# Start-up of a hand-synchronised transformer-layer kernel: bulk loads moved to the ScalarE queue, first item's key split moved to VectorE, first item's stacks loaded in halves

A Trainium2 kernel in raw Bass, reviewed for correctness before it was run.

## The reference

~~~python
import numpy as np
import jax
import jax.numpy as jnp
def _softmax(x, axis=-1):
    return jax.nn.softmax(x, axis=axis)
def _gelu(x):
    return jax.nn.gelu(x, approximate=True)
def _silu(x):
    return jax.nn.silu(x)
def _sigmoid(x):
    return jax.nn.sigmoid(x)
def _layernorm(x, axis=-1, eps=1e-05):
    m = jnp.mean(x, axis=axis, keepdims=True)
    v = jnp.var(x, axis=axis, keepdims=True)
    return (x - m) / jnp.sqrt(v + eps)
def _scatter_add(tgt, idx, src, axis=0):
    return tgt.at[idx].add(src)
def _segment_sum(src, seg, n):
    return jax.ops.segment_sum(src, seg, n)
kernel_name = 'mk_hybrid_d1_jaxref_r8_54b01c'
def setup_inputs(seed: int=0):
    np.random.seed(seed)
    _w = jnp.asarray
    def _L0_attn_a_setup():
        import jax, jax.numpy as jnp
        import numpy as np
        B, T, D, H = (4, 256, 128, 16)
        HD = D // H
        ROPE_BASE = 10000.0
        def rotate_half(x):
            x1 = x[..., ::2]
            x2 = x[..., 1::2]
            return jnp.stack((-x2, x1), axis=-1).reshape(x.shape)
        def rope_tables(seq_len, dim, dtype=jnp.float32):
            inv = 1.0 / ROPE_BASE ** (jnp.arange(0, dim, 2, dtype=jnp.float32) / dim)
            t = jnp.arange(seq_len, dtype=jnp.float32)
            freqs = jnp.einsum('i,j->ij', t, inv)
            emb = jnp.concatenate((freqs, freqs), axis=-1)
            return (jnp.cos(emb).astype(dtype)[None, None], jnp.sin(emb).astype(dtype)[None, None])
        key = jax.random.key(seed)
        ks = jax.random.split(key, 9)
        s = 0.02
        return {'x': jax.random.normal(ks[0], (B, T, D), jnp.float32), 'Wq': jax.random.normal(ks[1], (D, D), jnp.float32) * s, 'bq': jnp.zeros((D,), jnp.float32), 'Wk': jax.random.normal(ks[2], (D, D), jnp.float32) * s, 'bk': jnp.zeros((D,), jnp.float32), 'Wv': jax.random.normal(ks[3], (D, D), jnp.float32) * s, 'bv': jnp.zeros((D,), jnp.float32), 'Wo': jax.random.normal(ks[4], (D, D), jnp.float32) * s, 'bo': jnp.zeros((D,), jnp.float32)}
    _L0_attn_a_in = _L0_attn_a_setup()
    def _L0_attn_b_setup():
        import jax, jax.numpy as jnp
        import numpy as np
        import math
        N_HEAD = 16
        def sparsemax_lastdim(z):
            z_sorted = jnp.flip(jnp.sort(z, axis=-1), axis=-1)
            cs = jnp.cumsum(z_sorted, axis=-1)
            d = z.shape[-1]
            rho = jnp.arange(1, d + 1, dtype=z.dtype)
            support = 1.0 + rho * z_sorted > cs
            k = jnp.maximum(jnp.sum(support, axis=-1, keepdims=True), 1)
            cs_k = jnp.take_along_axis(cs, k - 1, axis=-1)
            tau = (cs_k - 1.0) / k.astype(z.dtype)
            return jnp.maximum(z - tau, 0.0)
        key = jax.random.key(seed)
        k1, k2, k3, k4, k5 = jax.random.split(key, 5)
        B, T, C = (2, 256, 128)
        x = jax.random.normal(k1, (B, T, C), dtype=jnp.float32)
        w_attn = jax.random.normal(k2, (C, 3 * C), dtype=jnp.float32) * (1.0 / math.sqrt(C))
        b_attn = jax.random.normal(k3, (3 * C,), dtype=jnp.float32) * 0.02
        w_proj = jax.random.normal(k4, (C, C), dtype=jnp.float32) * (1.0 / math.sqrt(C))
        b_proj = jax.random.normal(k5, (C,), dtype=jnp.float32) * 0.02
        return {'x': x, 'w_attn': w_attn, 'b_attn': b_attn, 'w_proj': w_proj, 'b_proj': b_proj}
    _L0_attn_b_in = _L0_attn_b_setup()
    def _L0_ffn_setup():
        import jax, jax.numpy as jnp
        import numpy as np
        DIM = 128
        HIDDEN = 384
        SCALE = 1.0 / 127.0
        def _dequant(w_int, dtype):
            return w_int.astype(dtype) * jnp.asarray(SCALE, dtype)
        key = jax.random.key(seed)
        k_x, k_g, k_u, k_d = jax.random.split(key, 4)
        x = jax.random.normal(k_x, (4, 256, DIM), dtype=jnp.float32)
        w_gate = jax.random.randint(k_g, (HIDDEN, DIM), -127, 128, dtype=jnp.int32)
        w_up = jax.random.randint(k_u, (HIDDEN, DIM), -127, 128, dtype=jnp.int32)
        w_down = jax.random.randint(k_d, (DIM, HIDDEN), -127, 128, dtype=jnp.int32)
        return {'x': x, 'w_gate': w_gate, 'w_up': w_up, 'w_down': w_down}
    _L0_ffn_in = _L0_ffn_setup()
    _d = {'L0_attn_a_x': _L0_attn_a_in['x'], 'L0_attn_a_Wq': _L0_attn_a_in['Wq'], 'L0_attn_a_bq': _L0_attn_a_in['bq'], 'L0_attn_a_Wk': _L0_attn_a_in['Wk'], 'L0_attn_a_bk': _L0_attn_a_in['bk'], 'L0_attn_a_Wv': _L0_attn_a_in['Wv'], 'L0_attn_a_bv': _L0_attn_a_in['bv'], 'L0_attn_a_Wo': _L0_attn_a_in['Wo'], 'L0_attn_a_bo': _L0_attn_a_in['bo'], 'L0_attn_b_w_attn': _L0_attn_b_in['w_attn'], 'L0_attn_b_b_attn': _L0_attn_b_in['b_attn'], 'L0_attn_b_w_proj': _L0_attn_b_in['w_proj'], 'L0_attn_b_b_proj': _L0_attn_b_in['b_proj'], 'L0_ffn_w_gate': _L0_ffn_in['w_gate'], 'L0_ffn_w_up': _L0_ffn_in['w_up'], 'L0_ffn_w_down': _L0_ffn_in['w_down']}
    _x0 = _d['L0_attn_a_x']
    _d['L0_attn_a_x'] = jax.random.normal(jax.random.fold_in(jax.random.key(seed), 1), (16, 256, 128), dtype=_x0.dtype)
    del _x0
    return _d
def reference(L0_attn_a_x, L0_attn_a_Wq, L0_attn_a_bq, L0_attn_a_Wk, L0_attn_a_bk, L0_attn_a_Wv, L0_attn_a_bv, L0_attn_a_Wo, L0_attn_a_bo, L0_attn_b_w_attn, L0_attn_b_b_attn, L0_attn_b_w_proj, L0_attn_b_b_proj, L0_ffn_w_gate, L0_ffn_w_up, L0_ffn_w_down):
    def _L0_attn_a_ref(x, Wq, bq, Wk, bk, Wv, bv, Wo, bo):
        import jax, jax.numpy as jnp
        import numpy as np
        B, T, D, H = (4, 256, 128, 16)
        HD = D // H
        ROPE_BASE = 10000.0
        def rotate_half(x):
            x1 = x[..., ::2]
            x2 = x[..., 1::2]
            return jnp.stack((-x2, x1), axis=-1).reshape(x.shape)
        def rope_tables(seq_len, dim, dtype=jnp.float32):
            inv = 1.0 / ROPE_BASE ** (jnp.arange(0, dim, 2, dtype=jnp.float32) / dim)
            t = jnp.arange(seq_len, dtype=jnp.float32)
            freqs = jnp.einsum('i,j->ij', t, inv)
            emb = jnp.concatenate((freqs, freqs), axis=-1)
            return (jnp.cos(emb).astype(dtype)[None, None], jnp.sin(emb).astype(dtype)[None, None])
        b, t, d = x.shape
        def proj(W, bias):
            return (x @ W.T + bias).reshape(b, t, H, HD).transpose(0, 2, 1, 3)
        q, k, v = (proj(Wq, bq), proj(Wk, bk), proj(Wv, bv))
        cos, sin = rope_tables(t, HD, x.dtype)
        q = q * cos + rotate_half(q) * sin
        k = k * cos + rotate_half(k) * sin
        scale = 1.0 / jnp.sqrt(jnp.asarray(HD, x.dtype))
        attn = jnp.einsum('bhqd,bhkd->bhqk', q, k) * scale
        attn = jax.nn.softmax(attn, axis=-1)
        out = jnp.einsum('bhqk,bhkd->bhqd', attn, v)
        out = out.transpose(0, 2, 1, 3).reshape(b, t, d)
        return out @ Wo.T + bo
    def _L0_attn_b_ref(x, w_attn, b_attn, w_proj, b_proj):
        import jax, jax.numpy as jnp
        import numpy as np
        import math
        N_HEAD = 16
        def sparsemax_lastdim(z):
            z_sorted = jnp.flip(jnp.sort(z, axis=-1), axis=-1)
            cs = jnp.cumsum(z_sorted, axis=-1)
            d = z.shape[-1]
            rho = jnp.arange(1, d + 1, dtype=z.dtype)
            support = 1.0 + rho * z_sorted > cs
            k = jnp.maximum(jnp.sum(support, axis=-1, keepdims=True), 1)
            cs_k = jnp.take_along_axis(cs, k - 1, axis=-1)
            tau = (cs_k - 1.0) / k.astype(z.dtype)
            return jnp.maximum(z - tau, 0.0)
        B, T, C = x.shape
        H = N_HEAD
        hd = C // H
        qkv = x @ w_attn + b_attn
        q, k, v = jnp.split(qkv, 3, axis=-1)
        q = q.reshape(B, T, H, hd).transpose(0, 2, 1, 3)
        k = k.reshape(B, T, H, hd).transpose(0, 2, 1, 3)
        v = v.reshape(B, T, H, hd).transpose(0, 2, 1, 3)
        att = jnp.einsum('bhqd,bhkd->bhqk', q, k) * (1.0 / math.sqrt(hd))
        causal = jnp.tril(jnp.ones((T, T), dtype=bool))
        att = jnp.where(causal[None, None], att, -jnp.inf)
        att = sparsemax_lastdim(att)
        y = jnp.einsum('bhqk,bhkd->bhqd', att, v)
        y = y.transpose(0, 2, 1, 3).reshape(B, T, C)
        return y @ w_proj + b_proj
    def _L0_ffn_ref(x, w_gate, w_up, w_down):
        import jax, jax.numpy as jnp
        import numpy as np
        DIM = 128
        HIDDEN = 384
        SCALE = 1.0 / 127.0
        def _dequant(w_int, dtype):
            return w_int.astype(dtype) * jnp.asarray(SCALE, dtype)
        wg = _dequant(w_gate, x.dtype)
        wu = _dequant(w_up, x.dtype)
        wd = _dequant(w_down, x.dtype)
        gate = jnp.einsum('bsd,hd->bsh', x, wg)
        up = jnp.einsum('bsd,hd->bsh', x, wu)
        h = jax.nn.silu(gate) * up
        return jnp.einsum('bsh,dh->bsd', h, wd)
    x = L0_attn_a_x
    x = x + _L0_attn_a_ref(_layernorm(x, axis=-1), L0_attn_a_Wq, L0_attn_a_bq, L0_attn_a_Wk, L0_attn_a_bk, L0_attn_a_Wv, L0_attn_a_bv, L0_attn_a_Wo, L0_attn_a_bo)
    x = x + _L0_ffn_ref(_layernorm(x, axis=-1), L0_ffn_w_gate, L0_ffn_w_up, L0_ffn_w_down)
    x = x + _L0_attn_b_ref(_layernorm(x, axis=-1), L0_attn_b_w_attn, L0_attn_b_b_attn, L0_attn_b_w_proj, L0_attn_b_b_proj)
    x = x + _L0_ffn_ref(_layernorm(x, axis=-1), L0_ffn_w_gate, L0_ffn_w_up, L0_ffn_w_down)
    return x
_drawn_inputs = setup_inputs
def setup_inputs(seed=0):
    import zlib
    import numpy as np
    out = dict(_drawn_inputs(seed))
    spreads = {'L0_attn_a_bq': (0.0, 0.8),
     'L0_attn_a_bk': (0.0, 0.8),
     'L0_attn_a_bv': (0.0, 0.1),
     'L0_attn_a_bo': (0.0, 0.1)}
    factors = {'L0_attn_a_Wq': 8.0,
     'L0_attn_a_Wk': 8.0,
     'L0_attn_a_Wv': 8.0,
     'L0_attn_b_w_attn': 8.0,
     'L0_attn_b_b_attn': 8.0,
     'L0_attn_b_w_proj': 8.0,
     'L0_attn_b_b_proj': 8.0}
    for name, (base, spread) in spreads.items():
        noise = np.random.default_rng([zlib.crc32(name.encode()), seed]).standard_normal(out[name].shape)
        drawn = base * np.exp(spread * noise) if base else spread * noise
        out[name] = jnp.asarray(drawn.astype(out[name].dtype))
    for name, factor in factors.items():
        out[name] = (out[name] * factor).astype(out[name].dtype)
    return out
~~~

## The kernel before

This version passed the check below.

Parts that the change does not touch are left out, as marked.

~~~python
from contextlib import ExitStack
import concourse.bass as bass
from concourse import mybir
import numpy as np
F32 = mybir.dt.float32
BF16 = mybir.dt.bfloat16
F32R = mybir.dt.float32r
I32 = mybir.dt.int32
ALU = mybir.AluOpType
ACT = mybir.ActivationFunctionType
AX = mybir.AxisListType
B, T, D, H = 16, 256, 128, 16
HD = D // H
P = 128
TT = T // P
HIDDEN = 384
NC_H = HIDDEN // P
EPS = 1e-5
SCALE = float(np.float32(1.0) / np.sqrt(np.float32(HD)))
STACKS = 4
PARTS = 3
STACK = PARTS * PARTS * HD
SHIFTED = STACK + PARTS
MASK_ROWS = 48
MASKED = SHIFTED + MASK_ROWS
REST = P - MASK_ROWS
NEG = -1.0e30
BISECTIONS = 28
W_SCALE = float(np.float32(1.0 / 127.0))
Q = 4
SEM = 16
ITEMS = 2 * B
V_ROW = 544
NEAR = 3
GROUPS = 3
WA = dict(q=0, qs=128, k=256, ks=384, bq=512, bqs=513, bk=514, bks=515, v=516, o=644, bvc=772, bo=900)
WA_COLS = 1028
WB = dict(q=0, k=128, v=256, o=384, bq=512, bk=513, bv=514, bvc=642, bo=770)
WB_COLS = 898
CC = dict(ident=0, cos=128, sin=384, invk=640, seg=896)
CC_COLS = 1152
CO = dict(mask=0, maskT=128, key_rows=256, query_rows=512)
CO_COLS = 768
ONCE = dict(set_v=-14, ones=-7, wb=6, masks=8, wf=12, sum_bias=20, fold_bias=22, cast_masks=24, cast_weights=40)
X_REST = {1: (3, 5), 11: (5, 8), 27: (8, 12), 43: (12, 16)}
SPARE = {-16: 34, -10: 60}
SPARE_SCORES = 4
SPARE_END = 29
def x_piece(n):
    return sum(first <= n for first, end in X_REST.values()) - 1
class Places:
    pass
def allocate(nc, ctx):
    m = Places()
    def sb(name, shape, dt=F32):
        return ctx.enter_context(nc.sbuf_tensor(name, shape, dt))
    m.x = sb("x", [P, B * TT, D])
    m.x2 = sb("x2", [P, B * TT, D])
    m.wa = sb("wa", [P, WA_COLS])
# ... lines 60 to 124 left out
    m.banks = ctx.enter_context(nc.psum_tensor("banks", [P, 8, 512], F32))
    m.passed = {e.engine: ctx.enter_context(nc.semaphore(f"passed_{n}"))
                for n, e in (("sp", nc.sync), ("pool", nc.gpsimd), ("dve", nc.vector), ("act", nc.scalar), ("pe", nc.tensor))}
    return m
def v_windows(v, tt):
    return v[:, tt, 0:32 * H].rearrange("p (h c) -> p h c", c=32)
def v_soft(v, tt, first):
    halves = v[:, tt, 0:528].rearrange("p (g x) -> p g x", g=2)[:, :, 0:256]
    return halves.rearrange("p g (e c) -> p g e c", c=32)[:, :, :, first:first + HD]
# ... lines 134 to 141 left out
FIRST_STEP = -32
LAST_STEP = 16 * (ITEMS - 1) + 96
AT = dict(a_bn=-29, a_aggr=-28, a_rstd=-27, a_norm=-24, xT=-23, q=-21, k=-18, v=-17,
# ... lines 145 to 151 left out
PLAIN = dict(a_bn=-30, a_norm=-25, v=-16, take_v=-14, store_k=-13, load_q=-13, shift_split_plain=20, shift=22,
             load_shift=23, load_rden=61, xb=67, f_aggr=72, up1=85, hid1=89, down=92)
LATE = ("xb", "proj", "residual", "f_bn", "f_aggr", "f_rstd", "f_norm", "fxT", "gu0", "gu1", "gu2", "up0", "up1", "up2",
        "hid0", "hid1", "hid2", "down", "f_residual", "store_x")
SECOND = dict(a_bn=-17, a_aggr=-17, a_rstd=-17, a_norm=-16, xT=-15, q=-14, cos_q=-14, sin_q=-14,
# ... lines 157 to 164 left out
TURNS = {what: {turn(n, what): n for n in range(ITEMS)} for what in AT}
# ... lines 166 to 171 left out
DENSE_USES = ("q", "k", "v", "fxT", "shift", "gu0", "gu1", "gu2", "xT", "down", "proj")
DENSE_BANKS = (5, 6, 7)
# ... lines 174 to 191 left out
def general_programs(nc, ctx, m, io):
    def sem(name):
        return ctx.enter_context(nc.semaphore(f"g_{name}"))
# ... lines 195 to 232 left out
    q_image = nc.dram_tensor("g_q_image", [5, P, T], BF16, kind="Internal").ap()
    k_image = nc.dram_tensor("g_k_image", [PARTS, P, T], BF16, kind="Internal").ap()
# ... lines 235 to 248 left out
    USES = ("xT", "q", "v", "shift", "proj")
# ... lines 250 to 257 left out
    def sp_program(sp):
        def batch(b):
            wait_apart(m, sp, q_split, b + 1)
            wait_apart(m, sp, k_split, b + 1)
            wait_apart(m, sp, stack_loaded, b * (6 * SEM))
            sp.dma_start(q_image[0:3].rearrange("s p t -> p s t"), m.parts[:, :, 0, :]).then_inc(q_stored, SEM)
            sp.dma_start(q_image[3:5].rearrange("s p t -> p s t"), m.parts[:, 0:2, 0, :]).then_inc(q_stored, SEM)
            sp.dma_start(k_image.rearrange("s p t -> p s t"), m.parts[:, :, 1, :]).then_inc(k_stored, SEM)
            wait_apart(m, sp, q_stored, (b + 1) * (2 * SEM))
            wait_apart(m, sp, k_stored, (b + 1) * SEM)
            wait_apart(m, sp, shifted_ready, b * H)
            for rep in range(PARTS):
                rows = slice(rep * PARTS * HD, (rep + 1) * PARTS * HD)
                sp.dma_start(qs[rows, :, :], q_rows[rep * HD:(rep + PARTS) * HD]).then_inc(stack_loaded, SEM)
                sp.dma_start(ks[rows, :, :], k_rows[0:PARTS * HD]).then_inc(stack_loaded, SEM)
            wait_apart(m, sp, dense_free, used(b, "shift") + 1)
            sp.dma_start(qs[STACK:SHIFTED, :, :], m.nmT[:, :]).then_inc(shift_rows, SEM)
            wait_apart(m, sp, f_done, b + 1)
            sp.dma_start(out_d[:, bass.ds(b * TT, TT), :], m.x2[:, bass.ds(b * TT, TT), :]).then_inc(stored, SEM)
        batches(sp, batch)
        sp.wait_ge(stored, B * SEM)
    def pool_program(pool):
        def split(b, which):
            step, done, store, each = ((q_step, q_split, q_stored, 2 * SEM), (k_step, k_split, k_stored, SEM))[which]
            qk = m.qk[:, which, :]
            wait_apart(m, pool, dense_free, used(b, "q") + 1)
            wait_apart(m, pool, store, b * each)
            pool.tensor_copy(m.parts[:, 0, which, :], qk).then_inc(step, 1)
            wait_apart(m, pool, step, b * 3 + 1)
            pool.tensor_tensor(qk, qk, m.parts[:, 0, which, :], ALU.subtract).then_inc(step, 1)
# ... lines 288 to 318 left out
    def dve_program(dve):
# ... lines 320 to 366 left out
        def batch(b):
# ... lines 368 to 373 left out
            for tt in range(TT):
                dve.tensor_scalar(m.a_xhat[:, tt, :], tile(m.x, b, tt), m.a_mv[:, tt, 0:1], m.a_rstd[:, tt:tt + 1],
                                  ALU.subtract, ALU.mult).then_inc(xhat_ready, 1)
            wait_apart(m, dve, dense_full, used(b, "q") + 1)
            dve.tensor_scalar(m.qk[:, 0, :], dense[:, 0:T], w[:, at["bq"]:at["bq"] + 1], SCALE, ALU.add, ALU.mult)
            dve.tensor_scalar(m.qk[:, 1, :], dense[:, T:2 * T], w[:, at["bk"]:at["bk"] + 1], None,
                              ALU.add).then_inc(dense_free, 1)
            wait_apart(m, dve, dense_full, used(b, "v") + 1)
            bv = w[:, at["bv"]:at["bv"] + D].rearrange("p (g i d) -> p g i d", g=Q, d=HD)
# ... lines 383 to 391 left out
            dve.tensor_tensor(m.x2[:, bass.ds(b * TT, TT), :], dense[:, 0:TT * D].rearrange("p (q d) -> p q d", q=TT),
                              m.xb[:, :, :], ALU.add).then_inc(dense_free, 1)
            wait_apart(m, dve, dense_free, (b + 1) * len(USES))
            for tt in range(TT):
# ... lines 396 to 400 left out
            for tt in range(TT):
                dve.tensor_scalar(m.f_xhat[:, tt, :], tile(m.x2, b, tt), m.f_mv[:, tt, 0:1], m.f_rstd[:, tt:tt + 1],
                                  ALU.subtract, ALU.mult).then_inc(f_xhat, 1)
            for c in range(NC_H):
                wait_apart(m, dve, f_gate_read, b * NC_H + (c + 1))
# ... lines 406 to 410 left out
            dve.tensor_tensor(m.x2[:, bass.ds(b * TT, TT), :], turn_bank[:, 0:TT * D].rearrange("p (q d) -> p q d", q=TT),
                              m.x2[:, bass.ds(b * TT, TT), :], ALU.add).then_inc(f_done, 1)
        batches(dve, batch)
    def act_program(act):
        def batch(b):
            wait_apart(m, act, dense_full, used(b, "xT") + 1)
            act.copy(m.a_xT[:, :], dense[:, 0:T]).then_inc(dense_free, 1)
            wait_apart(m, act, dense_full, used(b, "shift") + 1)
            act.copy(m.nmT[:, :], dense_b[0:PARTS * H, 0, 0:T]).then_inc(dense_free, 1)
            for j in range(H):
                g, i = divmod(j, Q)
# ... lines 422 to 520 left out
def main_phase(nc, ctx, m, io):
    def sem(name):
        return ctx.enter_context(nc.semaphore(name))
# ... lines 524 to 557 left out
    f_xhat = sem("f_xhat")
    f_high = sem("f_high")
    full = [sem(f"dense_full{i}") for i in range(len(DENSE_BANKS))]
    freed = [sem(f"dense_freed{i}") for i in range(len(DENSE_BANKS))]
    q_step = sem("q_step")
    k_step = sem("k_step")
    q_split = sem("q_split")
    k_split = sem("k_split")
    q_stored = sem("q_stored")
    k_stored = sem("k_stored")
    q_loaded = sem("q_loaded")
    k_loaded = sem("k_loaded")
    scores_ready = sem("scores_ready")
    reduced = sem("reduced")
    tau_step = sem("tau_step")
    excess_ready = sem("excess_ready")
    shift_step = sem("shift_step")
    shift_split = sem("shift_split")
    shift_rows = sem("shift_rows")
    shifted_ready = sem("shifted_ready")
    probs_ready = sem("probs_ready")
    pv_done = sem("pv_done")
    ot_ready = sem("ot_ready")
    ot_stored = sem("ot_stored")
    oc_loaded = sem("oc_loaded")
# ... lines 583 to 594 left out
    q_image = nc.dram_tensor("q_image", [5, P, T], BF16, kind="Internal").ap()
    k_image = nc.dram_tensor("k_image", [PARTS, P, T], BF16, kind="Internal").ap()
    o_image = nc.dram_tensor("o_image", [2, Q, 4, HD, T], F32, kind="Internal").ap()
    r_image = nc.dram_tensor("r_image", [H, T], F32, kind="Internal").ap()
# ... lines 599 to 628 left out
    def tiles(x, n):
        b = n % B
        return x[:, b * TT:(b + 1) * TT, :]
    def home(n):
        return m.x if is_soft(n) else m.x2
    general = general_programs(nc, ctx, m, io)
    with nc.Block() as block:
        @block.sync
        def _(sp):
            def store_q(n):
                sp.wait_ge(q_split, n + 1)
                wait(sp, q_loaded, q_loads(n) * SEM)
                sp.dma_start(q_image[0:3].rearrange("s p t -> p s t"), m.parts[:, :, 0, :]).then_inc(q_stored, SEM)
                sp.dma_start(q_image[3:5].rearrange("s p t -> p s t"), m.parts[:, 0:2, 0, :]).then_inc(q_stored, SEM)
            def store_k(n):
                sp.wait_ge(k_split, n + 1)
                wait(sp, k_loaded, n * (3 * SEM))
                sp.dma_start(k_image.rearrange("s p t -> p s t"), m.parts[:, :, 1, :]).then_inc(k_stored, SEM)
            def load_q(n):
                r = n % STACKS
                sp.wait_ge(q_stored, (n + 1) * (2 * SEM))
                wait(sp, shifted_ready, (n - STACKS + 1) * H)
                for rep in range(PARTS):
                    rows = slice(rep * PARTS * HD, (rep + 1) * PARTS * HD)
                    sp.dma_start(m.qs[r][rows, :, :], q_rows[rep * HD:(rep + PARTS) * HD]).then_inc(q_loaded, SEM)
                if not is_soft(n):
                    sp.dma_start(m.qs[r][STACK:SHIFTED, :, :], m.zero_rows[:, :]).then_inc(q_loaded, SEM)
            def load_mask_rows(r, which):
                stack = (m.ks, m.qs)[which][r]
                sp.wait_ge(mask_rows_cast, 2)
                src = m.mask_rows[:, which, :].rearrange("c (o t) -> c o t", o=1).broadcast_to((MASK_ROWS, H, T))
                sp.dma_start(stack[SHIFTED:MASKED, :, :], src).then_inc(mask_rows_loaded, SEM)
            def load_k(n):
                r = n % STACKS
                sp.wait_ge(k_stored, (n + 1) * SEM)
                wait(sp, shifted_ready, (n - STACKS + 1) * H)
                for rep in range(PARTS):
                    rows = slice(rep * PARTS * HD, (rep + 1) * PARTS * HD)
                    sp.dma_start(m.ks[r][rows, :, :], k_rows[0:PARTS * HD]).then_inc(k_loaded, SEM)
            def load_shift(n):
                wait_freed(sp, "shift", n)
                sp.dma_start(m.qs[n % STACKS][STACK:SHIFTED, :, :], m.nmT[:, :]).then_inc(shift_rows, SEM)
            def store_out(n):
                sp.wait_ge(ot_ready, n + 1)
                wait(sp, oc_loaded, n * (2 * SEM))
                wait(sp, den_loaded, n * (2 * SEM))
                for g in range(2):
                    sp.dma_start(o_image[g].rearrange("i c d t -> (i c d) t"), m.ot[:, g, :])\
                      .then_inc(ot_stored, SEM)
            def load_out(n):
                sp.wait_ge(ot_stored, (n + 1) * (2 * SEM))
                wait(sp, rden_ready, n)
                for c in range(2):
                    src = o_image[:, :, 2 + c, 0, :].rearrange("g i (s t) -> (g i) s t", t=32)
                    sp.dma_start(m.den[64 * c:64 * c + 64, :], src).then_inc(den_loaded, SEM)
                wait(sp, ocn_ready, n)
                for c in range(2):
                    src = o_image[:, :, c, :, :].rearrange("g i d t -> (g i) d t")
                    sp.dma_start(m.oc[64 * c:64 * c + 64, :], src).then_inc(oc_loaded, SEM)
            def store_rden(n):
                sp.wait_ge(rden_ready, n + 1)
                wait(sp, rden_loaded, n * SEM)
                sp.dma_start(r_image.rearrange("h (s t) -> (h s) t", t=32), m.rden_c[:, :]).then_inc(rden_stored, SEM)
            def load_rden(n):
                sp.wait_ge(rden_stored, (n + 1) * SEM)
                wait(sp, ocn_ready, n)
                src = r_image.rearrange("h (o t) -> h o t", o=1).broadcast_to((H, HD, T))
                sp.dma_start(m.rden[:, :], src).then_inc(rden_loaded, SEM)
            def store_x(n):
                wait_freed(sp, "down", n)
                sp.dma_start(tiles(out_d, n), tiles(m.x2, n)).then_inc(out_stored, SEM)
            sp.dma_start(m.x[:, 0:TT, :], x_d[:, 0:TT, :]).then_inc(x_loaded, SEM)
            sp.dma_start(m.cc[:, 0:CC["cos"]], io["consts"][:, 0:CC["cos"]]).then_inc(ident_loaded, SEM)
            sp.dma_start(m.wa[:, 0:WA["v"]], io["wa"][:, 0:WA["v"]]).then_inc(wqk_loaded, SEM)
            sp.dma_start(m.cc[:, CC["cos"]:CC["invk"]], io["consts"][:, CC["cos"]:CC["invk"]]).then_inc(rope_loaded, SEM)
            sp.dma_start(m.wa[:, WA["v"]:], io["wa"][:, WA["v"]:]).then_inc(wvo_loaded, SEM)
            sp.dma_start(m.x[:, TT:NEAR * TT, :], x_d[:, TT:NEAR * TT, :]).then_inc(x_near_loaded, SEM)
            for step in range(FIRST_STEP, LAST_STEP):
                if step == ONCE["ones"]:
                    sp.wait_ge(ones_set, 2)
                    for r in range(STACKS):
                        sp.dma_start(m.ks[r][STACK:SHIFTED, :, :], m.one_rows[:, :]).then_inc(ones_rows, SEM)
                if step in X_REST:
                    first, end = X_REST[step]
                    sp.dma_start(m.x[:, first * TT:end * TT, :], x_d[:, first * TT:end * TT, :])\
                      .then_inc(x_rest_loaded[x_piece(first)], SEM)
                if step == ONCE["wb"]:
                    sp.dma_start(m.wb[:, :], io["wb"]).then_inc(wb_loaded, SEM)
                if step == ONCE["masks"]:
                    sp.dma_start(m.cc[:, CC["invk"]:], io["consts"][:, CC["invk"]:CC_COLS]).then_inc(masks_loaded, SEM)
                    sp.dma_start(m.co[:, :], io["consts"][:, CC_COLS:]).then_inc(masks_loaded, SEM)
                if step == ONCE["wf"]:
                    sp.dma_start(m.wf_int[:, :], io["wf"]).then_inc(wf_loaded, SEM)
                if (n := due(step, "load_shift")) is not None:
                    load_shift(n)
                if (n := due(step, "store_out")) is not None and is_soft(n):
                    store_out(n)
                if (n := due(step, "store_q")) is not None:
                    store_q(n)
                if (n := due(step, "store_k")) is not None:
                    store_k(n)
                if (n := due(step, "load_q")) is not None:
                    load_q(n)
                if (n := due(step, "load_out")) is not None and is_soft(n):
                    load_out(n)
                if (n := due(step, "load_k")) is not None:
                    load_k(n)
                if (n := due(step, "store_rden")) is not None and is_soft(n):
                    store_rden(n)
                if (n := due(step, "load_rden")) is not None and is_soft(n):
                    load_rden(n)
                if (n := due(step, "store_x")) is not None and not is_soft(n):
                    store_x(n)
                n, j = divmod(step - 3 * H, H)
                if 0 <= n < 2 * STACKS and j == 9:
                    load_mask_rows(*divmod(n, 2))
            sp.wait_ge(flag_step, 3)
            redo = sp.value_load(m.redo[0:1, 0:1], min_val=0, max_val=1)
            sp.wait_ge(out_stored, B * SEM)
            with sp.If(redo > 0):
                sp.sem_inc(main_done, 1)
                general.sp(sp)
        @block.gpsimd
        def _(pool):
            def rstd_a(n):
                pool.wait_ge(a_eps, n + 1)
                wait(pool, a_xhat, n * TT)
                pool.tensor_tensor(m.a_rstd[:, :], m.a_ve[:, :], m.neghalf[:, 0:TT], ALU.pow).then_inc(a_rstd, 1)
# ... lines 757 to 759 left out
            def rstd_f(n):
# ... lines 761 to 765 left out
                pool.tensor_tensor(m.f_bias[:, :], m.f_neg[:, :], m.f_rstd[:, :], ALU.mult).then_inc(f_bias, 1)
            def split(n, which):
                step, done, stored, each = ((q_step, q_split, q_stored, 2 * SEM), (k_step, k_split, k_stored, SEM))[which]
                base = q_steps(n)
                qk = m.qk[:, which, :]
                high, middle, low = (m.parts[:, s, which, :] for s in range(PARTS))
                wait_freed(pool, "k" if which and is_soft(n) else "q", n)
                if is_soft(n):
                    pool.tensor_tensor(qk, m.tc[:, which, :], m.ts[:, which, :], ALU.add).then_inc(step, 1)
                    base += 1
                    pool.wait_ge(step, base)
                wait(pool, stored, n * each)
                pool.tensor_copy(high, qk).then_inc(step, 1)
                pool.wait_ge(step, base + 1)
                pool.tensor_tensor(qk, qk, high, ALU.subtract).then_inc(step, 1)
                pool.wait_ge(step, base + 2)
                pool.tensor_copy(middle, qk).then_inc(step, 1)
                pool.wait_ge(step, base + 3)
                pool.tensor_tensor(low, qk, middle, ALU.subtract).then_inc(done, 1)
            def split_shift(n):
                if is_soft(n):
# ... lines 787 to 794 left out
                pool.wait_ge(shift_step, n * 3 + 1)
                pool.tensor_tensor(m.nm_rest[:, :, :], nm, out[0], ALU.subtract).then_inc(shift_step, 1)
                pool.wait_ge(shift_step, n * 3 + 2)
                pool.tensor_copy(out[1], m.nm_rest[:, :, :]).then_inc(shift_step, 1)
                pool.wait_ge(shift_step, n * 3 + 3)
                pool.tensor_tensor(out[2], m.nm_rest[:, :, :], out[1], ALU.subtract).then_inc(shift_split, 1)
            def note_excess(n):
                pool.wait_ge(tau_step, (n - B) * 3 + 3)
# ... lines 803 to 825 left out
            def clear_v(n):
                pool.wait_ge(pv_done, (n - STACKS + 1) * Q)
                pool.memset(m.v[n % STACKS][:, :, :], 0.0).then_inc(v_cleared, 1)
            def set_v(r):
                pool.memset(m.v[r][:, :, :], 0.0).then_inc(v_set, 1)
                pool.wait_ge(v_set, 2 * r + 1)
                for tt in range(TT):
                    ins = pool.memset(v_soft(m.v[r], tt, 16), 1.0)
                ins.then_inc(v_set, 1)
            pool.memset(m.neghalf[:, :], -0.5).then_inc(consts, 1)
            pool.memset(m.one_rows[:, :], 1.0).then_inc(ones_set, 1)
            pool.memset(m.zero_rows[:, :], 0.0).then_inc(ones_set, 1)
            pool.memset(m.one_col[:, :], 1.0).then_inc(consts, 1)
            pool.wait_ge(consts, 2)
            set_v(0)
            for step in range(FIRST_STEP, LAST_STEP):
# ... lines 842 to 846 left out
                    split_shift(n)
                for c in range(NC_H):
                    if (n := due(step, f"hid{c}")) is not None:
                        hidden(n, c)
                if (n := due(step, "a_rstd")) is not None:
                    rstd_a(n)
                if (n := due(step, "f_rstd")) is not None:
                    rstd_f(n)
                if (n := due(step, "xb")) is not None:
                    add_bias(n)
                if (n := due(step, "split_q")) is not None:
                    split(n, 0)
                if (n := due(step, "split_k")) is not None:
                    split(n, 1)
                if (n := due(step, "excess")) is not None and not is_soft(n):
                    note_excess(n)
                if step == ONCE["set_v"]:
                    for r in range(1, STACKS):
                        set_v(r)
                if (n := due(step, "v")) is not None and B <= n < B + STACKS:
                    clear_v(n)
            pool.wait_ge(flag_step, 3)
            redo = pool.value_load(m.redo[0:1, 0:1], min_val=0, max_val=1)
            with pool.If(redo > 0):
                pool.wait_ge(main_done, 1)
                general.pool(pool)
        @block.vector
        def _(dve):
            def stats_a(n):
# ... lines 876 to 879 left out
                elif is_soft(n):
                    dve.wait_ge(x_rest_loaded[x_piece(n)], SEM)
                else:
                    wait_freed(dve, "down", n - B)
                for tt in range(TT):
                    dve.bn_stats(m.a_stats[:, tt, :], tiles(m.x, n)[:, tt, :]).then_inc(a_stats, 1)
            def aggregate_a(n):
# ... lines 887 to 890 left out
                dve.wait_ge(a_var, n * TT + TT)
                dve.tensor_scalar(m.a_ve[:, :], m.a_mv[:, :, 1], EPS, None, ALU.add).then_inc(a_eps, 1)
            def stats_f(n):
                wait_freed(dve, "proj", n)
                for tt in range(TT):
                    dve.bn_stats(m.f_stats[:, tt, :], tiles(home(n), n)[:, tt, :]).then_inc(f_stats, 1)
            def aggregate_f(n):
# ... lines 898 to 901 left out
                dve.wait_ge(f_var, n * TT + TT)
                dve.tensor_scalar(m.f_ve[:, :], m.f_mv[:, :, 1], EPS, None, ALU.add).then_inc(f_eps, 1)
            def rope_cos(n, which, use):
                wait(dve, (q_split, k_split)[which], n)
                if n == 0:
                    dve.wait_ge(rope_loaded, SEM)
                    dve.wait_ge(wqk_loaded, SEM)
                wait_filled(dve, use, n)
                bias = WA["b" + use]
                dve.scalar_tensor_tensor(m.tc[:, which, :], bank(use, n)[:, 0:T], m.wa[:, bias:bias + 1],
                                         m.cc[:, CC["cos"]:CC["cos"] + T], ALU.add, ALU.mult)
            def rope_sin(n, which, use):
                wait_filled(dve, use, n)
                bias = WA["b" + use + "s"]
                frees(dve.scalar_tensor_tensor(m.ts[:, which, :], bank(use, n)[:, T:2 * T], m.wa[:, bias:bias + 1],
                                               m.cc[:, CC["sin"]:CC["sin"] + T], ALU.add, ALU.mult), use, n)
            def reduce_head(n, h):
                dve.wait_ge(scores_ready, n * H + (h + 1))
                scores = score_banks[:, h % 2, :]
                if is_soft(n):
                    dve.tensor_reduce(m.nm[:, n % STACKS, h, :], scores.rearrange("p (q k) -> p q k", q=TT), AX.X,
                                      ALU.max, negate=True).then_inc(reduced, 1)
                else:
                    if h == 0:
                        wait(dve, excess_ready, n - B - 1)
                    dve.max(m.z8[:, n % 2, h, 0, :], scores[:, 0:P])
                    dve.max(m.z8[:, n % 2, h, 1, :], scores[:, P:P + T]).then_inc(reduced, 1)
            def tau(n):
                b = n - B
# ... lines 931 to 934 left out
                dve.tensor_tensor_scan(cs, m.cc[:, CC["seg"]:CC["seg"] + 256], z, 0.0, ALU.mult,
                                       ALU.add).then_inc(tau_step, 1)
                dve.wait_ge(tau_step, b * 3 + 1)
                dve.scalar_tensor_tensor(cs, cs, -1.0, m.cc[:, CC["invk"]:CC["invk"] + 256], ALU.add,
# ... lines 939 to 964 left out
            def residual_f(n):
                wait_filled(dve, "down", n)
                x = tiles(home(n), n)
                frees(dve.tensor_tensor(x, bank("down", n)[:, 0:TT * D].rearrange("p (q d) -> p q d", q=TT), x, ALU.add),
                      "down", n)
            def cast_masks():
                dve.wait_ge(masks_loaded, 2 * SEM)
                dve.tensor_copy(m.mask_b[:, :], m.co[:, CO["mask"]:CO["mask"] + P])
                dve.tensor_copy(m.maskT_b[:, :], m.co[:, CO["maskT"]:CO["maskT"] + P]).then_inc(casts, 1)
                dve.wait_ge(wb_loaded, SEM)
                dve.tensor_scalar(m.bq_scaled[:, :], m.wb[:, WB["bq"]:WB["bq"] + 1], SCALE, None,
                                  ALU.mult).then_inc(bq_ready, 1)
            def cast_weights():
                for which, name in enumerate(("key_rows", "query_rows")):
                    dve.tensor_copy(m.mask_rows[:, which, :], m.co[0:MASK_ROWS, CO[name]:CO[name] + T])\
                       .then_inc(mask_rows_cast, 1)
                dve.wait_ge(wf_loaded, SEM)
                dve.tensor_copy(m.w_gate_up[:, :], m.wf_int[:, 0:2 * HIDDEN]).then_inc(dequantised, 1)
                dve.tensor_scalar(m.wf[:, :], m.wf_int[:, :], W_SCALE, None, ALU.mult).then_inc(dequantised, 1)
            def fold_bias():
                dve.wait_ge(bias_summed, 1)
                dve.tensor_tensor(m.bias[:, 0, :], out_bank[:, 0:D], m.wa[:, WA["bo"]:WA["bo"] + D],
                                  ALU.add).then_inc(bias_ready, 1)
                dve.tensor_tensor(m.bias[:, 1, :], out_bank[:, D:2 * D], m.wb[:, WB["bo"]:WB["bo"] + D],
                                  ALU.add).then_inc(bias_ready, 1)
            for step in range(FIRST_STEP, LAST_STEP):
                n, h = divmod(step, H)
# ... lines 992 to 1006 left out
                if (n := due(step, "f_aggr")) is not None:
                    aggregate_f(n)
                if (n := due(step, "tau")) is not None and not is_soft(n):
                    tau(n)
                if (n := due(step, "cos_q")) is not None and is_soft(n):
                    rope_cos(n, 0, "q")
                if (n := due(step, "sin_q")) is not None and is_soft(n):
                    rope_sin(n, 0, "q")
                if (n := due(step, "cos_k")) is not None and is_soft(n):
                    rope_cos(n, 1, "k")
                if (n := due(step, "sin_k")) is not None and is_soft(n):
                    rope_sin(n, 1, "k")
                if (n := due(step, "invert")) is not None and is_soft(n):
                    invert(n)
                if (n := due(step, "a_bn")) is not None:
                    stats_a(n)
                if (n := due(step, "a_aggr")) is not None:
                    aggregate_a(n)
                if (n := due(step, "fxT")) is not None:
                    take_fx_low(n)
                for c in range(NC_H):
                    if (n := due(step, f"up{c}")) is not None:
                        up_times(n, c)
                if (n := due(step, "f_residual")) is not None:
                    residual_f(n)
# ... lines 1032 to 1044 left out
        def _(act):
# ... lines 1046 to 1050 left out
            def take_qk(n):
                wait(act, q_split, n)
                wait(act, k_split, n)
                if n == B:
                    act.wait_ge(bq_ready, 1)
# ... lines 1056 to 1073 left out
            def take_v(n):
                wait(act, pv_done, (n - STACKS + 1) * Q)
                if n < STACKS:
                    act.wait_ge(v_set, 2 * n + 2)
# ... lines 1078 to 1093 left out
            def probs(n, j):
# ... lines 1095 to 1098 left out
                act.activation(m.pt[:, (n * Q + g) % GROUPS, i, 0:size], shifted_banks[:, j % 2, 0:size],
                               ACT.Exp if is_soft(n) else ACT.Relu,
                               scale=SCALE if is_soft(n) else 1.0).then_inc(probs_ready, 1)
            def take_out(n):
                act.wait_ge(pv_done, n * Q + Q)
# ... lines 1104 to 1110 left out
            def take_fxT(n):
                wait_filled(act, "fxT", n)
                if n > 0:
                    wait_filled(act, "gu2", n - 1)
                act.copy(m.f_high[:, :], bank("fxT", n)[:, 0:T]).then_inc(f_high, 1)
            def gate(n, c):
                turn = n * NC_H + c
                wait(act, hid_ready, turn - 2)
                wait_filled(act, f"gu{c}", n)
                src = bank(f"gu{c}", n)[:, 0:T]
                act.activation(m.th[:, turn % 3, :], src, ACT.Tanh, scale=0.5 * W_SCALE)
                act.activation(m.g05[:, turn % 3, :], src, ACT.Copy, scale=0.5 * W_SCALE * W_SCALE).then_inc(gate_read, 1)
            for step in range(FIRST_STEP, LAST_STEP):
                if (n := due(step, "take_out")) is not None:
                    take_out(n)
                if (n := due(step, "q")) is not None and not is_soft(n):
                    take_qk(n)
                if (n := due(step, "take_v")) is not None:
                    take_v(n)
                if (n := due(step, "fxT")) is not None:
                    take_fxT(n)
                if (n := due(step, "shift")) is not None:
                    take_shift(n)
                if (n := due(step, "xT")) is not None:
                    take_xT(n)
                for c in range(NC_H):
# ... lines 1137 to 1151 left out
        def _(pe):
# ... lines 1153 to 1160 left out
            def project(n, use):
# ... lines 1162 to 1164 left out
                if n == B:
                    pe.wait_ge(wb_loaded, SEM)
                if use == "q":
                    wait_freed(pe, "xT", n)
# ... lines 1169 to 1224 left out
                for tt in range(TT):
                    for c in range(NC_H):
                        ins = pe.matmul(bank("down", n)[:, tt * D:(tt + 1) * D], m.hid[:, c, tt * P:(tt + 1) * P],
                                        down_w[:, c * D:(c + 1) * D], start=(c == 0), stop=(c == NC_H - 1))
                fills(ins, "down", n)
            def blocks(scores, size):
                return scores.rearrange("p (t x) -> p t x", t=TT)[:, :, 0:size]
            def twice(mask, size):
                return mask[:, 0:size].rearrange("p (o k) -> p o k", o=1).broadcast_to((P, TT, size))
            def pass1(n, h):
                r = n % STACKS
                qs, ks = m.qs[r], m.ks[r]
                if h == 0:
                    pe.wait_ge(q_loaded, q_loads(n + 1) * SEM)
                    pe.wait_ge(k_loaded, (n + 1) * (3 * SEM))
                if n == B and h == 0:
                    pe.wait_ge(mask_rows_loaded, 2 * STACKS * SEM)
                wait(pe, reduced, n * H + (h - 1))
                scores = score_banks[:, h % 2, :]
                if is_soft(n):
                    for qt in range(TT):
                        ins = pe.matmul(scores[:, qt * T:(qt + 1) * T], qs[0:STACK, h, qt * P:(qt + 1) * P],
                                        ks[0:STACK, h, :], start=True, stop=True)
                else:
                    pe.matmul(scores[:, 0:P], qs[0:MASKED, h, 0:P], ks[0:MASKED, h, 0:P],
# ... lines 1250 to 1257 left out
            def pass2(n, j):
                r = n % STACKS
                qs, ks = m.qs[r], m.ks[r]
                if n == 0 and j == 0:
                    pe.wait_ge(ones_rows, STACKS * SEM)
                if j == 0:
                    pe.wait_ge(shift_rows, (n + 1) * SEM)
# ... lines 1265 to 1294 left out
            def spare():
                pe.matmul(shifted_banks[:, 1, 0:T], m.ident_b[:, :], twice(m.ident_b, P), start=True, stop=True)
            def sum_bias():
                pe.wait_ge(wvo_loaded, SEM)
                pe.matmul(out_bank[:, 0:D], m.wa[:, WA["bvc"]:WA["bvc"] + D], m.wa[:, WA["o"]:WA["o"] + D],
                          start=True, stop=True)
                pe.wait_ge(wb_loaded, SEM)
                pe.matmul(out_bank[:, D:2 * D], m.wb[:, WB["bvc"]:WB["bvc"] + D], m.wb[:, WB["o"]:WB["o"] + D],
                          start=True, stop=True).then_inc(bias_summed, 1)
# ... lines 1304 to 1348 left out
            with pe.If(redo > 0):
                pe.wait_ge(main_done, 1)
                general.pe(pe)
def stack_kernel(nc, io):
    with ExitStack() as ctx:
        m = allocate(nc, ctx)
        main_phase(nc, ctx, m, io)
def shape_constants():
# ... lines 1357 to 1370 left out
    c[:, CC["invk"]:CC["invk"] + 256] = np.tile(f32(1.0) / np.arange(1, 9, dtype=f32), 32)
# ... lines 1372 to 1374 left out
    c[:, CC["seg"]:CC["seg"] + 256] = np.tile(np.arange(8) > 0, 32)
    return c
def kernel(**inputs):
# ... lines 1378 to 1404 left out
    io = {n: nc.dram_tensor(n + "_in", v.shape, mybir.dt.from_np(v.dtype), kind="ExternalInput").ap()
          for n, v in arrays.items()}
    io["out"] = nc.dram_tensor("out_0", (B, T, D), F32, kind="ExternalOutput").ap()
# ... lines 1408 to 1411 left out
~~~

## The change

The change shortens the time before the first attention scores. The `wb` and `wf` weight loads, the mask loads and the later activation loads leave the sync queue for the ScalarE queue, so after its own start-up loads and the ones rows the sync queue serves only the per-item traffic. The first item's key split runs on VectorE beside the query split on GpSimd. The first item's query and key stacks arrive in two halves of eight heads, each under its own semaphore, so that scoring begins once the first half is in.

~~~diff
--- before.py
+++ after.py
@@ -40,12 +40,12 @@
 CC = dict(ident=0, cos=128, sin=384, invk=640, seg=896)
 CC_COLS = 1152
 CO = dict(mask=0, maskT=128, key_rows=256, query_rows=512)
 CO_COLS = 768
-ONCE = dict(set_v=-14, ones=-7, wb=6, masks=8, wf=12, sum_bias=20, fold_bias=22, cast_masks=24, cast_weights=40)
-X_REST = {1: (3, 5), 11: (5, 8), 27: (8, 12), 43: (12, 16)}
-SPARE = {-16: 34, -10: 60}
-SPARE_SCORES = 4
+ONCE = dict(set_v=-14, ones=-31, bulk=-22, sum_bias=20, fold_bias=22, cast_masks=24, cast_weights=40)
+X_REST = {-22: (3, 5), 1: (5, 8), 27: (8, 12), 43: (12, 16)}
+SPARE = {-16: 34, -10: 12}
+SPARE_SCORES = 3
 SPARE_END = 29
 def x_piece(n):
     return sum(first <= n for first, end in X_REST.values()) - 1
 class Places:
@@ -566,8 +566,10 @@
     q_stored = sem("q_stored")
     k_stored = sem("k_stored")
     q_loaded = sem("q_loaded")
     k_loaded = sem("k_loaded")
+    first_q_loaded = sem("first_q_loaded")
+    first_k_loaded = sem("first_k_loaded")
     scores_ready = sem("scores_ready")
     reduced = sem("reduced")
     tau_step = sem("tau_step")
     excess_ready = sem("excess_ready")
@@ -637,35 +639,44 @@
         def _(sp):
             def store_q(n):
                 sp.wait_ge(q_split, n + 1)
                 wait(sp, q_loaded, q_loads(n) * SEM)
+                if n == 1:
+                    sp.wait_ge(first_q_loaded, PARTS * SEM)
                 sp.dma_start(q_image[0:3].rearrange("s p t -> p s t"), m.parts[:, :, 0, :]).then_inc(q_stored, SEM)
                 sp.dma_start(q_image[3:5].rearrange("s p t -> p s t"), m.parts[:, 0:2, 0, :]).then_inc(q_stored, SEM)
             def store_k(n):
                 sp.wait_ge(k_split, n + 1)
                 wait(sp, k_loaded, n * (3 * SEM))
+                if n == 1:
+                    sp.wait_ge(first_k_loaded, PARTS * SEM)
                 sp.dma_start(k_image.rearrange("s p t -> p s t"), m.parts[:, :, 1, :]).then_inc(k_stored, SEM)
             def load_q(n):
                 r = n % STACKS
                 sp.wait_ge(q_stored, (n + 1) * (2 * SEM))
                 wait(sp, shifted_ready, (n - STACKS + 1) * H)
+                first = H // 2 if n == 0 else 0
+                for rep in range(PARTS if n == 0 else 0):
+                    rows = slice(rep * PARTS * HD, (rep + 1) * PARTS * HD)
+                    sp.dma_start(m.qs[r][rows, 0:first, :], q_rows[rep * HD:(rep + PARTS) * HD, 0:first])\
+                      .then_inc(first_q_loaded, SEM)
                 for rep in range(PARTS):
                     rows = slice(rep * PARTS * HD, (rep + 1) * PARTS * HD)
-                    sp.dma_start(m.qs[r][rows, :, :], q_rows[rep * HD:(rep + PARTS) * HD]).then_inc(q_loaded, SEM)
+                    sp.dma_start(m.qs[r][rows, first:H, :], q_rows[rep * HD:(rep + PARTS) * HD, first:H])\
+                      .then_inc(q_loaded, SEM)
                 if not is_soft(n):
                     sp.dma_start(m.qs[r][STACK:SHIFTED, :, :], m.zero_rows[:, :]).then_inc(q_loaded, SEM)
-            def load_mask_rows(r, which):
-                stack = (m.ks, m.qs)[which][r]
-                sp.wait_ge(mask_rows_cast, 2)
-                src = m.mask_rows[:, which, :].rearrange("c (o t) -> c o t", o=1).broadcast_to((MASK_ROWS, H, T))
-                sp.dma_start(stack[SHIFTED:MASKED, :, :], src).then_inc(mask_rows_loaded, SEM)
             def load_k(n):
                 r = n % STACKS
                 sp.wait_ge(k_stored, (n + 1) * SEM)
                 wait(sp, shifted_ready, (n - STACKS + 1) * H)
+                first = H // 2 if n == 0 else 0
+                for rep in range(PARTS if n == 0 else 0):
+                    rows = slice(rep * PARTS * HD, (rep + 1) * PARTS * HD)
+                    sp.dma_start(m.ks[r][rows, 0:first, :], k_rows[0:PARTS * HD, 0:first]).then_inc(first_k_loaded, SEM)
                 for rep in range(PARTS):
                     rows = slice(rep * PARTS * HD, (rep + 1) * PARTS * HD)
-                    sp.dma_start(m.ks[r][rows, :, :], k_rows[0:PARTS * HD]).then_inc(k_loaded, SEM)
+                    sp.dma_start(m.ks[r][rows, first:H, :], k_rows[0:PARTS * HD, first:H]).then_inc(k_loaded, SEM)
             def load_shift(n):
                 wait_freed(sp, "shift", n)
                 sp.dma_start(m.qs[n % STACKS][STACK:SHIFTED, :, :], m.nmT[:, :]).then_inc(shift_rows, SEM)
             def store_out(n):
@@ -707,19 +718,8 @@
                 if step == ONCE["ones"]:
                     sp.wait_ge(ones_set, 2)
                     for r in range(STACKS):
                         sp.dma_start(m.ks[r][STACK:SHIFTED, :, :], m.one_rows[:, :]).then_inc(ones_rows, SEM)
-                if step in X_REST:
-                    first, end = X_REST[step]
-                    sp.dma_start(m.x[:, first * TT:end * TT, :], x_d[:, first * TT:end * TT, :])\
-                      .then_inc(x_rest_loaded[x_piece(first)], SEM)
-                if step == ONCE["wb"]:
-                    sp.dma_start(m.wb[:, :], io["wb"]).then_inc(wb_loaded, SEM)
-                if step == ONCE["masks"]:
-                    sp.dma_start(m.cc[:, CC["invk"]:], io["consts"][:, CC["invk"]:CC_COLS]).then_inc(masks_loaded, SEM)
-                    sp.dma_start(m.co[:, :], io["consts"][:, CC_COLS:]).then_inc(masks_loaded, SEM)
-                if step == ONCE["wf"]:
-                    sp.dma_start(m.wf_int[:, :], io["wf"]).then_inc(wf_loaded, SEM)
                 if (n := due(step, "load_shift")) is not None:
                     load_shift(n)
                 if (n := due(step, "store_out")) is not None and is_soft(n):
                     store_out(n)
@@ -738,11 +738,8 @@
                 if (n := due(step, "load_rden")) is not None and is_soft(n):
                     load_rden(n)
                 if (n := due(step, "store_x")) is not None and not is_soft(n):
                     store_x(n)
-                n, j = divmod(step - 3 * H, H)
-                if 0 <= n < 2 * STACKS and j == 9:
-                    load_mask_rows(*divmod(n, 2))
             sp.wait_ge(flag_step, 3)
             redo = sp.value_load(m.redo[0:1, 0:1], min_val=0, max_val=1)
             sp.wait_ge(out_stored, B * SEM)
             with sp.If(redo > 0):
@@ -855,9 +852,9 @@
                 if (n := due(step, "xb")) is not None:
                     add_bias(n)
                 if (n := due(step, "split_q")) is not None:
                     split(n, 0)
-                if (n := due(step, "split_k")) is not None:
+                if (n := due(step, "split_k")) is not None and n > 0:
                     split(n, 1)
                 if (n := due(step, "excess")) is not None and not is_soft(n):
                     note_excess(n)
                 if step == ONCE["set_v"]:
@@ -914,8 +911,21 @@
                 wait_filled(dve, use, n)
                 bias = WA["b" + use + "s"]
                 frees(dve.scalar_tensor_tensor(m.ts[:, which, :], bank(use, n)[:, T:2 * T], m.wa[:, bias:bias + 1],
                                                m.cc[:, CC["sin"]:CC["sin"] + T], ALU.add, ALU.mult), use, n)
+            def split_first_k():
+                qk = m.qk[:, 1, :]
+                high, middle, low = (m.parts[:, s, 1, :] for s in range(PARTS))
+                wait_freed(dve, "k", 0)
+                dve.tensor_tensor(qk, m.tc[:, 1, :], m.ts[:, 1, :], ALU.add).then_inc(k_step, 1)
+                dve.wait_ge(k_step, 1)
+                dve.tensor_copy(high, qk).then_inc(k_step, 1)
+                dve.wait_ge(k_step, 2)
+                dve.tensor_tensor(qk, qk, high, ALU.subtract).then_inc(k_step, 1)
+                dve.wait_ge(k_step, 3)
+                dve.tensor_copy(middle, qk).then_inc(k_step, 1)
+                dve.wait_ge(k_step, 4)
+                dve.tensor_tensor(low, qk, middle, ALU.subtract).then_inc(k_split, 1)
             def reduce_head(n, h):
                 dve.wait_ge(scores_ready, n * H + (h + 1))
                 scores = score_banks[:, h % 2, :]
                 if is_soft(n):
@@ -1015,8 +1025,10 @@
                 if (n := due(step, "cos_k")) is not None and is_soft(n):
                     rope_cos(n, 1, "k")
                 if (n := due(step, "sin_k")) is not None and is_soft(n):
                     rope_sin(n, 1, "k")
+                    if n == 0:
+                        split_first_k()
                 if (n := due(step, "invert")) is not None and is_soft(n):
                     invert(n)
                 if (n := due(step, "a_bn")) is not None:
                     stats_a(n)
@@ -1119,9 +1131,28 @@
                 wait_filled(act, f"gu{c}", n)
                 src = bank(f"gu{c}", n)[:, 0:T]
                 act.activation(m.th[:, turn % 3, :], src, ACT.Tanh, scale=0.5 * W_SCALE)
                 act.activation(m.g05[:, turn % 3, :], src, ACT.Copy, scale=0.5 * W_SCALE * W_SCALE).then_inc(gate_read, 1)
+            def load_mask_rows(r, which):
+                stack = (m.ks, m.qs)[which][r]
+                act.wait_ge(mask_rows_cast, 2)
+                src = m.mask_rows[:, which, :].rearrange("c (o t) -> c o t", o=1).broadcast_to((MASK_ROWS, H, T))
+                act.dma_start(stack[SHIFTED:MASKED, :, :], src).then_inc(mask_rows_loaded, SEM)
+            def load_weights():
+                act.dma_start(m.wb[:, :], io["wb"]).then_inc(wb_loaded, SEM)
+                act.dma_start(m.cc[:, CC["invk"]:], io["consts"][:, CC["invk"]:CC_COLS]).then_inc(masks_loaded, SEM)
+                act.dma_start(m.co[:, :], io["consts"][:, CC_COLS:]).then_inc(masks_loaded, SEM)
+                act.dma_start(m.wf_int[:, :], io["wf"]).then_inc(wf_loaded, SEM)
             for step in range(FIRST_STEP, LAST_STEP):
+                if step in X_REST:
+                    first, end = X_REST[step]
+                    act.dma_start(m.x[:, first * TT:end * TT, :], x_d[:, first * TT:end * TT, :])\
+                       .then_inc(x_rest_loaded[x_piece(first)], SEM)
+                if step == ONCE["bulk"]:
+                    load_weights()
+                n, j = divmod(step - 3 * H, H)
+                if 0 <= n < 2 * STACKS and j == 9:
+                    load_mask_rows(*divmod(n, 2))
                 if (n := due(step, "take_out")) is not None:
                     take_out(n)
                 if (n := due(step, "q")) is not None and not is_soft(n):
                     take_qk(n)
@@ -1233,9 +1264,12 @@
                 return mask[:, 0:size].rearrange("p (o k) -> p o k", o=1).broadcast_to((P, TT, size))
             def pass1(n, h):
                 r = n % STACKS
                 qs, ks = m.qs[r], m.ks[r]
-                if h == 0:
+                if n == 0 and h == 0:
+                    pe.wait_ge(first_q_loaded, PARTS * SEM)
+                    pe.wait_ge(first_k_loaded, PARTS * SEM)
+                if h == (H // 2 if n == 0 else 0):
                     pe.wait_ge(q_loaded, q_loads(n + 1) * SEM)
                     pe.wait_ge(k_loaded, (n + 1) * (3 * SEM))
                 if n == B and h == 0:
                     pe.wait_ge(mask_rows_loaded, 2 * STACKS * SEM)
~~~

## The check

The check is the build for the chip, then a run in the instruction-level simulator with its race detector on. The run must end, and the outputs must be finite and agree with the reference within bounds. The ways it can end:

A. it passes
B. a data race: two accesses to the same memory (SBUF, PSUM or DRAM) that nothing orders, a PSUM bank conflict among them
C. a semaphore race: a wait that different increments can meet, or an increment or clear that is not ordered with a wait and can change what the wait sees
D. deadlock or hang: instructions wait on each other for ever, whether the build finds the cycle, the simulator stops, or the run times out
E. NaN or inf turns up in an output or on the way
F. wrong values: finite, but they differ from the reference by more than the check allows
G. a read of memory that was never written or still holds another tile's data, or an access out of bounds
H. the build refuses the kernel: no space, an operand or instruction that the hardware rules do not allow, or a check of the builder such as low-precision accumulation
I. the chip stops the program with an error

## The review, before the run

**k_step and k_split, now raised by two engines (least trust).** `split_first_k` raises `k_step` four times and `k_split` once. The pool version does the same for a soft item: add, copy, subtract and copy on `step`, then `done`. For n=1, assuming the unseen `q_steps(1)` is 4 as those counts require, the pool's first wait asks for 5. That is VectorE's four plus the pool's own add.

Order between the two engines: `split(1, 1)` starts with `wait_freed(pool, "k", 1)`, raised by `rope_sin(1, 1, "k")`. That follows `rope_cos`, which holds `wait(dve, (q_split, k_split)[which], n)`, here `k_split >= 1`. All of VectorE's increments therefore precede the pool's, and no wait can be met by the wrong ones. The pool skips item 0 through `and n > 0`, so nothing is counted twice.

**Data in split_first_k.** `tc` and `ts` come from VectorE itself. `wait_freed(dve, "k", 0)` waits for `rope_sin` to complete, the signal the pool relied on before. Every read of `qk`, `high` and `middle` after a write has a `k_step` wait between. The pool's query split touches index 0 of `parts` and `qk`, so the two are disjoint. Item 1 rewrites `tc` after `k_split >= 1`, and `parts` after `wait(pool, stored, n * each)`. The arithmetic and dtypes are unchanged.

**Half loads.** For n=0, `first` is 8. Three DMAs raise `first_q_loaded` to 48 and three raise `q_loaded` to 48. The key side is the same.
- PE waits for 48 on both first semaphores at h=0, and for `q_loads(1) * SEM` = 48 and `3 * SEM` = 48 at h=8. Heads 0–7 read only the first half. `pass2` for item 0 needs all of `pass1`'s reductions, so it comes after both waits.
- For n>0, `first` is 0. The extra loop is empty and the slice `0:H` is the old transfer.
- `q_rows` must be rows × heads × time for `[..., 0:first]`. It already fed the three-dimensional `qs[r][rows, :, :]`, so this fits.

**DRAM images.** `store_q(1)` overwrites `q_image`, which both halves read. It waits for `q_loaded` and, under `if n == 1`, for `first_q_loaded`. `store_k(1)` does likewise. Later items follow in the sync engine's order. Rewriting stack 0 at item 4 waits for `shifted_ready` and comes after both half loads were seen complete. Item 1's loads cannot meet item 0's `q_loaded` wait, because `store_q(1)` comes first.

**Loads on ScalarE.** The destinations and semaphores are the old ones.
- `masks_loaded` still gets two increments of 16. Each x piece has its own semaphore.
- `x_piece` uses only the values of `X_REST`, which are unchanged as ranges: firsts 3, 5, 8, 12.
- Piece (5, 8) is issued at step 1, long before item 5's statistics.
- The old loads into `wb`, `co`, `cc` and `wf_int` had no guard against earlier users either, so an alias harmed by the earlier load is unlikely. The allocation is partly unseen.

**Deadlock.** The only new blocking wait on ScalarE is `act.wait_ge(mask_rows_cast, 2)`, first at step 57. VectorE casts at step 40, after `wf_loaded`, whose DMA ScalarE issued at step -22. `split_first_k` waits only on VectorE's own progress. At step -31 the sync engine waits for two pool memsets issued before the pool's loop.

**Mask and ones rows.** The eight mask DMAs total 128, matching `2 * STACKS * SEM`. Rows from `SHIFTED` up have no other writer in the code shown. The ones rows are 72–74 and the key loads end at row 71, so moving the ones earlier is safe.

**Warm-up matmuls.** The new `SPARE` and `SPARE_SCORES` values should change only repetition counts. `SPARE_END` is unchanged. The loop using them is not shown.

**Remaining doubt.** It lies in unseen allocation and helper lines, and in two more semaphores.

Chances: A 87%, B 4%, C 3%, D 2%, E 0.5%, F 1%, G 1%, H 1%, I 0.5%.

Forecast: A

## The result

The version passed the check. It also gave the right result on a Trainium2 chip.

## Which parts matter

Each of these was run through the same check:

- the change without its part at lines 651 to 667 (from `for rep in range(PARTS):`) of the kernel before: deadlocked ("DeadlockException: Deadlock detected! / simulate(): machine quiescent with 12 timeline(s) still parked — deadlock: /   core 0 I-10567: parked on SemWait { wait: SyncWait { sync_type: semaphore, id: 158, ant_name: Some("first_q_loaded"), wait_mode: sem_ge_imm, wait_value: Some(48), wait_reg: None }, receive_overhead_ns: 12 }")
- the change without its part at lines 1019 to 1237 (from `if (n := due(step, "invert")) is not None and is_soft(n):`) of the kernel before: deadlocked ("DeadlockException: Deadlock detected! / simulate(): machine quiescent with 6 timeline(s) still parked — deadlock: /   core 0 I-10539: parked on SemWait { wait: SyncWait { sync_type: semaphore, id: 156, ant_name: Some("q_loaded"), wait_mode: sem_ge_imm, wait_value: Some(48), wait_reg: None }, receive_overhead_ns: 12 }")

## Why

The check passed, and a Trainium2 chip gave the right result. Both runs with a part left out stopped in a deadlock. The first shows that the waits and increments must move together; the second fits that but leaves out several things at once. Neither tests a guard against overwriting.

**Half loads.** `load_q(0)` and `load_k(0)` now issue `PARTS` DMAs for heads 0–7 and `PARTS` for heads 8–15. That is 3 × 16 = 48 on each of `first_q_loaded`, `first_k_loaded`, `q_loaded` and `k_loaded`. PE waits for the first pair under `if n == 0 and h == 0:` and for the second at `if h == (H // 2 if n == 0 else 0):`, which is head 8. For n > 0, `first` is 0 and the transfers are the old ones.

The run without lines 651 to 667 keeps the old whole loads. Nothing then raises `first_q_loaded`, while two waits for 48 remain: the sync engine's in `store_q(1)` and PE's in `pass1(0, 0)`. In code order the sync engine passes `load_q(0)`, which raises only `q_loaded`, and later meets `store_q(1)`. PE meets its wait before its first score matmul. Both would wait for increments that no instruction makes. The message names `first_q_loaded` at 48 but does not say which engine is parked there.

**The DRAM images.** `store_q(1)` overwrites `q_image`, which both halves of item 0 read. `wait(sp, q_loaded, q_loads(n) * SEM)` now counts only the second half, and the added `sp.wait_ge(first_q_loaded, PARTS * SEM)` counts the first. `store_k(1)` has the same pair. Queue order alone would not replace both waits of a pair, since the Trainium skill's DMA page says that placing two DMAs on the same queue is no substitute for a completion wait, and that nothing orders DMAs across the 16 engines.

**The key split on VectorE.** `split_first_k` makes four `k_step` increments and one on `k_split`, as many as the pool's split makes for a soft item. The pool skips item 0 through `is not None and n > 0`. With three increments, VectorE would park at its own `dve.wait_ge(k_step, 4)`; with that wait lowered too, the pool's count for item 1 would come up one short and it would park (not run). The line that defines `q_steps` is left out, so its value of 4 is inferred from those increments.

The two engines' increments do not mix. `rope_cos(1, 1, "k")` waits for `k_split` at 1, `rope_sin(1, 1, "k")` follows on VectorE, and the pool's `wait_freed` for item 1 needs that. Inside the split, `wait_freed(dve, "k", 0)` follows the write of `ts`, and each later step has its own `k_step` wait.

**The second run.** It leaves out lines 1019 to 1237, which hold three things: the call of `split_first_k`, all the loads on ScalarE, and PE's new waits. The pool still skips item 0's key split, so `k_split` never reaches 1. The sync loop visits `store_k` before `load_q` within a step. PE's old wait for `q_loaded` at 48 stands at head 0. If item 0's `store_k` comes before its `load_q`, PE waits for a load that the sync engine cannot issue, and the sync engine waits for `k_split`. The printed wait fits this. The steps for item 0 are left out and only one of six parked timelines is printed. The run does not separate the missing split from the missing loads.

**Loads on ScalarE.** Semaphores and totals are unchanged: 32 for `masks_loaded` and 8 × 16 = 128 for `mask_rows_loaded`. ScalarE issues the bulk at step -22. Its first wait for `mask_rows_cast` is at step 57, and VectorE casts at step 40.

**Not settled.** No run removed a DRAM guard, the pool's skip, or a single `k_step` increment. Whether the start became faster is not shown.

## On a chip

The chip run gave the right result, which settles correctness for that run, but no time is shown. The Trainium skill's SBUF page says that a VectorE instruction with two SBUF inputs contends with a GpSimd instruction that reads SBUF, so the two splits side by side may gain less than their separation suggests; nothing shown measures it.

## The review in hindsight

The forecast was right. Two steps decided it: the count for `k_step` across two engines, closed through `rope_cos`'s wait on `k_split`, and the check that `store_q(1)` and `store_k(1)` wait for both halves. The review also paired each new wait with its increments, the pairing that the first deadlocked run breaks.

One step has a real flaw. It says "VectorE casts at step 40, after `wf_loaded`". In `cast_weights` the two copies that raise `mask_rows_cast` come before `dve.wait_ge(wf_loaded, SEM)`. What they need is `m.co`, covered by `dve.wait_ge(masks_loaded, 2 * SEM)` in `cast_masks` at step 24. The conclusion stands, because ScalarE issued that load too at step -22, but the wrong dependency was named.

## What to carry to other kernels

When one load is split over two semaphores, list every waiter on the old one: each reader needs the half it reads, and each overwriter of the source needs both halves. Order on a DMA queue does not stand in for a completion wait when the later DMA reads what the earlier one writes. When work moves to another engine, check that its increments moved with it, since both runs here with a part left out ended parked on a wait whose increments never came. A wait whose increments never come parks its engine; a missing overwrite guard parks nothing, and no run here tested one, so look for it by reading as well.
